# A change to a kernel

A Trainium2 kernel in raw Bass. Each change is traced through the code before it is run; then its result is given, and at the end why.

## The inputs

From the reference program:

~~~python
kernel_name = 'mk_xattn_ffn_d1_seqx_r4_4ace4d'
~~~

The reference program's inputs, by name, type and shape:

~~~text
x: float32 [32, 100, 256]
ctx_768: float32 [32, 361, 192]
L0_xattn_ln1_g: float32 [256]
L0_xattn_ln1_b: float32 [256]
L0_xattn_ln2_g: float32 [192]
L0_xattn_ln2_b: float32 [192]
L0_xattn_Wq: float32 [256, 256]
L0_xattn_bq: float32 [256]
L0_xattn_Wk: float32 [192, 256]
L0_xattn_bk: float32 [256]
L0_xattn_Wv: float32 [192, 256]
L0_xattn_bv: float32 [256]
L0_xattn_Wo: float32 [256, 256]
L0_xattn_bo: float32 [256]
L0_ffn_ws1: float32 [256, 256]
L0_ffn_bs1: float32 [256]
L0_ffn_ws2: float32 [256, 256]
L0_ffn_bs2: float32 [256]
L0_ffn_We1: float32 [31, 256, 256]
L0_ffn_Be1: float32 [31, 256]
L0_ffn_We2: float32 [31, 256, 256]
L0_ffn_Be2: float32 [31, 256]
L0_ffn_Wr: float32 [256, 31]
L0_ffn_br: float32 [31]
~~~

## The kernel

This version passes the check below. Parts that the changes do not touch are left out, as marked.

~~~python
import concourse.bass as bass
from concourse import mybir
from contextlib import ExitStack
F32 = mybir.dt.float32
BF16 = mybir.dt.bfloat16
I32 = mybir.dt.int32
U32 = mybir.dt.uint32
ALU = mybir.AluOpType
ACT = mybir.ActivationFunctionType
AX = mybir.AxisListType
P = 128
B, LQ, LK = 32, 100, 361
D1, D2, E = 256, 192, 256
NE, TOP = 31, 3
INTER = 256
# ... lines 16 to 20 left out
TOKENS = B * LQ
TILES = TOKENS // P
S_E = 8
CAP = TOKENS + P
ROUTED_TILES = (TOKENS * TOP - NE) // P + NE
LIST_END = TOKENS + NE * CAP
FULL_FIRST = (TOKENS * TOP - NE * (P - 1) + P - 1) // P
REC = NE + 8
RQ = D2 + 1
# ... lines 30 to 38 stand in the diff
        self.fixed = isinstance(j, int)
    def back(self, k):
        return At(self.j, self.r - k, self.n)
    def count(self, k=0):
        assert self.r + k >= 0
        return self.r + k if self.fixed else self.j * self.n + (self.r + k)
    def has(self, k):
        assert self.fixed or self.r >= k
        return self.r >= k
    def slot(self, m):
        return self.r % m
    def turn(self, m, k=0):
        assert self.r // m + k >= 0
        return self.r // m + k if self.fixed else self.j * (self.n // m) + (self.r // m + k)
def alone(eng):
    eng.nop(nofuse=True)
def walk(eng, step, lo, hi, n, head=0, tail=0):
# ... lines 56 to 59 left out
    with eng.Fori(0, passes) as j:
        for r in range(lo + head, lo + head + n):
            step(At(j, r, n))
    for i in range(lo + head + n * passes, hi):
# ... lines 64 to 70 stand in the diff
def ends(i):
    return LAST.index(i) if i in LAST else None
ALONE = [t for t in range(TILES) if LAST[t] + 5 >= B]
def batch(i):
    return i if 0 <= i < B else None
def ended(i):
# ... lines 77 to 83 stand in the diff
    with stack:
        def sb(name, shape, dt=F32):
            return stack.enter_context(nc.sbuf_tensor(name, shape, dt))
        def ring(n, name, shape, dt=F32):
            return [sb(f"{name}{i}", shape, dt) for i in range(n)]
        def two(name, shape, dt=F32):
# ... lines 90 to 96 stand in the diff
        w2_all = sb("w2_all", [P, NE + 1, 2 * D1])
        tok = sb("tok", [P, 2, TOKENS])
        b1_all = sb("b1_all", [P, NE + 1, 2])
        b2_all = sb("b2_all", [P, 4, D1])
        ident = sb("ident", [P, P])
        ones, tri = sb("ones", [P, P], BF16), sb("tri", [P, P], BF16)
# ... lines 103 to 109 stand in the diff
        bank = [stack.enter_context(nc.psum_tensor(f"bank{i}", [P, 512], F32)) for i in range(8)]
        wqt_s, wo_s, bo_s, wk_aug, wv_aug, rows_s = (
# ... lines 112 to 115 left out
        over = {1: [w1_all[:, EARLY1:NE, :].rearrange("p e n -> p (e n)"), 0],
                2: [w2_all[:, EARLY2:NE, :].rearrange("p e n -> p (e n)"), 0]}
        def lend(which, parts, width):
            area, at = over[which]
            over[which][1] += width
            assert over[which][1] <= area.shape[1], (which, over[which][1])
            return area[0:parts, at:at + width]
        c_sb = [lend(2, P, 3 * D2).rearrange("p (t d) -> p t d", d=D2) for _ in range(SLOTS)]
# ... lines 124 to 130 stand in the diff
        ones_f = w2_all[:, 16, 0:P]
        cols_s = sb("cols_s", [P, 16])
        g1_s, b1_s, bq_s, bk_s, bv_s = (cols_s[:, 2 * k:2 * k + 2] for k in range(5))
# ... lines 134 to 169 stand in the diff
        z1_ps, q_ps = bank[6][:, 0:2 * P], bank[6][:, 2 * P:4 * P]
        attn_ps = bank[7][:, 0:OW]
        down_ps = [bank[0][:, 0:D1], bank[1][:, 0:D1]]
        up_ps = [bank[2][:, 0:2 * P], bank[3][:, 0:2 * P]]
        tile_ps = [bank[4][:, 0:2 * P], bank[5][:, 0:2 * P]]
        last_ps = [bank[k][:, 0:D1] for k in (4, 5, 6, 7, 1, 0)]
        count_ps, table_ps = bank[4][:, 0:NE], bank[5][:, 0:3 * NT]
        query_weights_in, value_weights_in, cols_in, small_in, made, shared_in, expert_in = sems(
            "query_weights_in", "value_weights_in", "cols_in", "small_in", "made", "shared_in", "expert_in")
        router_in, router_ready, fold_t_made, fold_t_ready, router_made, x_dev_made, x_part_made, parts_read = sems(
# ... lines 180 to 187 stand in the diff
            "aug_ready", "folds_made", "fold_q_ready", "qs_ready", "folds_ready", "dve_chain", "ctx_stat6", "x_stat6", "ctx_stats",
# ... lines 189 to 195 left out
        (h_transposed, h_t_copied, logit_sum, top_vals, neg_made, top_idx, idx_float, picks_made, mask_made,
         msum_made, meta_made, rank_made, slot_sum, slot_picks, slots_made, rsum_made, gates_made) = sems(
            "h_transposed", "h_t_copied", "logit_sum", "top_vals", "neg_made", "top_idx", "idx_float",
# ... lines 199 to 237 stand in the diff
            return eng.value_load(table[0:1, col:col + 1, t.r:t.r + 1].rearrange("a b c -> a (b c)"),
                                  min_val=0 if col == 0 else TOKENS, max_val=top)
        def rated_wait(eng, t):
            if t in ALONE:
                eng.wait_ge(resid_rstd, ALONE.index(t) + 1)
            else:
# ... lines 244 to 251 stand in the diff
            def load_ctx(b):
# ... lines 253 to 255 left out
                sp.dma_start(c_sb[b % SLOTS], ctx_t[b].rearrange("p (t d) -> p t d", d=D2)).then_inc(c_in[b % SLOTS], 16)
            def load_x(t):
# ... lines 258 to 264 stand in the diff
            load_ctx(0)
            sp.dma_start(wv_aug[:, :, 0:D2], wvt.rearrange("(c p) e -> p c e", p=P)).then_inc(value_weights_in, 16)
# ... lines 267 to 270 left out
            def step(i):
# ... lines 272 to 274 left out
                    load_x(starts(i + 4))
# ... lines 276 to 285 stand in the diff
                    sp.dma_start(w2_all[:, NE, :], w2[NE]).then_inc(shared_in, 16)
                if 1 <= i <= len(w1_order):
                    e = w1_order[i - 1]
                    sp.dma_start(w1_all[:, e, :], w1[e]).then_inc(expert_in, 16)
                if 1 <= i <= len(w2_order):
                    e = w2_order[i - 1]
                    if e == 10:
# ... lines 293 to 346 stand in the diff
                if t.has(XS):
                    sp.wait_ge(y_made, t.count(S_E + 1 - XS))
                alone(sp)
                first = table_entry(sp, t, 1, LIST_END)
# ... lines 351 to 355 left out
            sp.wait_ge(pads_out, (len(PADS_SP) + 1) * 16)
# ... lines 357 to 373 stand in the diff
            n = [0]
            def const(ins):
                n[0] += 1
                ins.then_inc(made, 1)
                return n[0]
# ... lines 379 to 398 left out
            const(pool.iota(iota_slot[:, :], pattern=[[CAP, NE]], base=TOKENS, channel_multiplier=0,
# ... lines 400 to 431 stand in the diff
                    pool.wait_ge(mask_made, t + 1)
                    if t >= 1:
# ... lines 434 to 439 stand in the diff
                    pool.wait_ge(slots_made, t + 1)
                    pool.wait_ge(meta_made, t + 1)
                    alone(pool)
                    for k in range(TOP):
                        pool.indirect_dma_start(xs, bass.IndirectOffsetOnAxis(ap=slot[s4][:, k:k + 1], axis=0),
                                                h_sb[s4][:, :], None).then_inc(scattered[s4], 16)
            pool.wait_ge(made, MADE)
# ... lines 447 to 467 stand in the diff
        @block.scalar
        def _(act):
            act.dma_start(cols_s[:, :], cols).then_inc(cols_in, 16)
            act.dma_start(rows_s.rearrange("p c n -> p (c n)"), rows.partition_broadcast(P)).then_inc(cols_in, 16)
# ... lines 472 to 486 left out
            def step(i):
# ... lines 488 to 511 left out
                if t is not None:
# ... lines 513 to 515 left out
                    if t >= 2:
                        act.wait_ge(gates_made, t - 1)
                    alone(act)
# ... lines 519 to 525 stand in the diff
                    act.activation(tok[:, 0, of_batch(b)], mix_ps, ACT.Copy)
# ... lines 527 to 546 left out
                if t is not None:
                    act.wait_ge(h_transposed, t + 1)
                    act.activation(tok[:, :, cut(t)], h_ps.rearrange("p (c q) -> p c q", c=2), ACT.Copy).then_inc(h_t_copied, 1)
                x = starts(i + 1)
                if x is not None:
# ... lines 552 to 563 stand in the diff
                if u.has(2):
                    act.wait_ge(down_made, u.count(-1))
                for m in range(2):
                    ins = act.activation(up[s][:, m * P:m * P + P], up_ps[s][:, m * P:m * P + P], ACT.Gelu,
# ... lines 568 to 571 left out
            for i in STEPS:
                if i == B + 1:
# ... lines 574 to 579 stand in the diff
            for u in range(2, S_E):
# ... lines 581 to 590 left out
            def routed(t):
                copy_t(t.back(-1))
                e = bass.ds(table_entry(act, t, 0, NE - 1), 1)
# ... lines 594 to 601 stand in the diff
                gelu_shared(S_E + NT + k)
        @block.vector
        def _(dve):
            def step(i):
# ... lines 606 to 608 left out
                if new is not None:
                    dve.wait_ge(c_in[new % SLOTS], (new // SLOTS + 1) * 16)
                    for k in range(3):
# ... lines 612 to 618 stand in the diff
                    dve.tensor_scalar(x_part[m2][:, :], attn_ps[:, RB:RB + NE], x_dev[:, mixed % 8:mixed % 8 + 1], None,
# ... lines 620 to 635 stand in the diff
                    dve.tensor_reduce(negmax[s][:, :], bank[s][0:LQ, 0:LK], AX.X, ALU.max, negate=True).then_inc(rowmax_made, 1)
# ... lines 637 to 646 stand in the diff
                    alone(dve)
                    dve.max(rec[r2][:, NE:NE + 8], rec[r2][:, 0:NE]).then_inc(top_vals, 1)
# ... lines 649 to 672 stand in the diff
                    dve.tensor_copy(h_sb[r4][:, WHO:WHO + TOP], idx8[r2][:, 0:TOP]).then_inc(idx_float, 1)
                if ranked is not None:
                    k2, k4 = ranked % 2, ranked % SLOTS
# ... lines 676 to 685 stand in the diff
                    dve.tensor_tensor(picks[r2][:, :, :], iota_e[:, :].unsqueeze(1).to_broadcast([P, TOP, NE]),
                                      h_sb[r4][:, WHO:WHO + TOP].unsqueeze(2).to_broadcast([P, TOP, NE]),
                                      ALU.is_equal).then_inc(picks_made, 1)
                if ranked is not None:
                    dve.wait_ge(slot_sum, ranked + 1)
                    dve.tensor_tensor(slotp[k2][:, :, :], picks[k2][:, :, :],
                                      slotf[k2][:, :].unsqueeze(1).to_broadcast([P, TOP, NE]),
# ... lines 693 to 699 stand in the diff
                        dve.wait_ge(msum_made, routed - 1)
                        dve.wait_ge(gates_made, routed - 1)
# ... lines 702 to 710 left out
                if new is not None:
                    n2 = new % 2
                    dve.wait_ge(ctx_stat6, new + 1)
                    if new_x is not None:
# ... lines 715 to 729 stand in the diff
                    dve.scalar_tensor_tensor(gates_all[:, ranked, 0:NE], exps[k2][:, :], rsum[k2][:, 0:1], mask[k2][:, :],
# ... lines 731 to 737 stand in the diff
                ins.then_inc(late_steps, 1)
# ... lines 739 to 825 left out
            late(dve.tensor_scalar(row0[0:1, 1, :], table_ps[0:1, NT:2 * NT], float(P), None, ALU.mult))
# ... lines 827 to 832 stand in the diff
                e = table_entry(dve, n, 0, NE - 1)
                if n.has(2):
                    dve.wait_ge(up_made, n.count(S_E - 1))
                dve.tensor_copy(w1b[n.slot(2)][:, :], w1_all[:, bass.ds(e, 1), :].rearrange("p o n -> p (o n)"))\
                   .then_inc(w1_ready, 1)
            def evac(t):
                s, sx = t.slot(2), t.slot(XS)
# ... lines 840 to 866 stand in the diff
            for t in range(NT - 2):
# ... lines 868 to 889 stand in the diff
                pe.wait_ge(x_norm, t + 1)
# ... lines 891 to 1139 left out
            for k, t in enumerate(late_tiles):
                u = S_E + NT + k
                if k + 1 < len(late_tiles):
                    up_shared(u + 1, late_tiles[k + 1])
# ... lines 1144 to 1150 stand in the diff
    import concourse.bacc as bacc
# ... lines 1152 to 1166 left out
    rows = np.zeros(2 * D1, np.float32)
# ... lines 1168 to 1189 left out
~~~

## The check

Each version is built for the chip and then run in the instruction-level simulator with its race detector on. The run must end, and the outputs must be finite and agree with the reference within bounds. A version can fail by a data race, a semaphore race, a deadlock, NaN or inf, wrong values, a read of memory that it has not written, or a refusal by the build. The simulator fills memory that was never written with NaN and refuses most reads of bytes that still belong to an earlier tile. The race detector takes semaphore waits and drains, with what follows from them, as order. Queue order serves between TensorE's matmuls and transposes, except in the row-tile case below; on another engine it does not order a compute instruction's write after an earlier compute instruction's read, whatever the distance. It also counts as data races, when nothing orders them, two engines on one PSUM bank and 32-partition quadrant, reads included; two matmuls from different row tiles of one tiling mode into one bank and quadrant; and two Pool instructions in which different Q7 cores both read or both write the same 16 partitions, the cores being counted from each operand's start partition. A wait on an engine's compute instruction covers its earlier compute instructions. Most reads of SBUF or PSUM bytes last written under another tensor's name are refused, padding included.

## Change 1, to the kernel above

~~~diff
--- before.py
+++ after.py
@@ -30,9 +30,11 @@
 QX = D2C + NE
 RA, RB = D1 + 1, D1 + 1 + NE
 OW = RB + NE
-WHO, EXPS, SUM, TOKEN = D1, D1 + TOP, D1 + 2 * TOP, D1 + 2 * TOP + 1
-ROW = TOKEN + 1
+WHO, EXPS, DST, SUM = D1, D1 + TOP, D1 + 2 * TOP, D1 + 3 * TOP
+ROW = SUM + 1
 SLOTS = 4
+XS = 6
+SPARE = XS * P
 class At:
     def __init__(self, j, r, n):
         self.j, self.r, self.n = j, r, n
@@ -64,7 +66,7 @@
         step(At(0, i, n))
 FIRST = [(P * t) // LQ for t in range(TILES)]
 LAST = [min(B - 1, (P * t + P - 1) // LQ) for t in range(TILES)]
-EARLY1, EARLY2 = 23, 18
+EARLY1, EARLY2 = 24, 18
 GROUPS = [(8, 11), (0, 1), (11, 14), (1, 3), (14, 17), (3, 5), (17, 20), (5, 7), (20, 23), (7, 8), (23, 25)]
 def starts(i):
     return FIRST.index(i) if i in FIRST else None
@@ -77,7 +79,7 @@
     return sum(1 for b in LAST if b <= i)
 def program(nc, x, ctx_t, cols, rows, wqt, wkt, wvt, wo, bo, w1, be1, w2, b2, wr, br, out):
     xs = nc.dram_tensor("expert_rows_in", [LIST_END + P, ROW], F32, kind="Internal").ap()
-    sums = [nc.dram_tensor(f"sum{k}", [TOKENS + P, D1], F32, kind="Internal").ap() for k in range(3)]
+    routed_rows = nc.dram_tensor("routed_rows", [SPARE + TOP * TOKENS, D1], F32, kind="Internal").ap()
     flat_x = x.rearrange("b t d -> (b t) d")
     flat_out = out.rearrange("b t d -> (b t) d")
     stack = ExitStack()
@@ -90,7 +92,6 @@
             return ring(2, name, shape, dt)
         def sems(*names):
             return [stack.enter_context(nc.semaphore(n)) for n in names]
-        XS = 6
         NT = ROUTED_TILES
         W = XS
         w1_all = sb("w1_all", [P, NE + 1, 2 * INTER])
@@ -103,7 +104,9 @@
         gates_all = sb("gates_all", [P, 28, NE + 1])
         gates_t = sb("gates_t", [P, 7, P])
         iota_slot, iota_e, tile_no = sb("iota_slot", [P, NE]), sb("iota_e", [P, NE]), sb("tile_no", [P, 1])
-        token_no = sb("token_no", [P, TILES])
+        spare_no = sb("spare_no", [P, XS])
+        base = sb("base", [P, TILES, D1])
+        shift = sb("shift", [P, 2, 39])
         pad_row = sb("pad_row", [1, NE], I32)
         pad_rows = sb("pad_rows", [P, ROW])
         msum = two("msum", [P, NE], BF16)
@@ -124,7 +127,12 @@
         z1 = [lend(2, P, D1) for _ in range(2)]
         zt0, zt1 = [lend(2, P, LK) for _ in range(2)], [lend(2, D2C, LK) for _ in range(2)]
         z = [lend(2, P, 3 * (D2 + 1)).rearrange("p (t d) -> p t d", d=D2 + 1) for _ in range(SLOTS)]
-        x_sb = [lend(1, P, D1) for _ in range(8)]
+        rec = [lend(1, P, REC) for _ in range(2)]
+        x_part, logit_part, exps, slotf = ([lend(1, P, NE) for _ in range(2)] for _ in range(4))
+        fold_o0, fold_o1 = lend(1, P, OW), lend(1, QX, OW)
+        assert over[1][1] <= 4 * INTER
+        over[1][1] = 4 * INTER
+        x_sb = [base[:, t, :] for t in range(TILES)]
         probs = [lend(1, LQ, LK) for _ in range(2)]
         probs_t = [lend(1, P, 3 * LQ).rearrange("p (t q) -> p t q", q=LQ) for _ in range(2)]
         z1t = [lend(1, P, 2 * P) for _ in range(2)]
@@ -134,36 +142,43 @@
         g2_0, g2_1, b2_0, b2_1 = cols_s[:, 10:11], cols_s[0:D2C, 11:12], cols_s[:, 12:13], cols_s[0:D2B, 13:14]
         bo_c = cols_s[:, 14:16]
         uq = sb("uq", [P, 2])
-        fold_q = sb("fold_q", [P, 2, RQ + NE])
+        w1b_all = sb("w1b_all", [P, 2, 2 * INTER])
+        fold_q = lend(1, P, 2 * (RQ + NE)).rearrange("p (c n) -> p c n", c=2)
+        first = w1b_all.rearrange("p s n -> p (s n)")
+        stats = first[:, 0:39 * 20].rearrange("p (i k n) -> p i k n", k=5, n=4)
+        dst_no = first[:, 780:855].rearrange("p (t k) -> p t k", k=TOP)
+        c6 = [first[:, 855 + 18 * k:873 + 18 * k].rearrange("p (k n) -> p k n", n=6) for k in range(2)]
+        x6, r6 = ([first[:, 891 + 12 * j + 6 * k:897 + 12 * j + 6 * k] for k in range(2)] for j in range(2))
+        br_s = first[:, 915:915 + NE]
+        wr_s = lend(1, P, 2 * NE).rearrange("p (c e) -> p c e", c=2)
         centred = fold_q[:, :, RQ:RQ + NE]
-        fold_o0, fold_o1 = sb("fold_o0", [P, OW]), sb("fold_o1", [QX, OW])
         fold_t = wqt_s[:, :, 0:RQ]
         qs0, qs1 = sb("qs0", [P, 2]), sb("qs1", [QX, 2])
         x_dev = sb("x_dev", [P, 8])
-        x_part, logit_part = two("x_part", [P, NE]), two("logit_part", [P, NE])
-        wr_s, br_s = sb("wr_s", [P, 2, NE]), sb("br_s", [P, NE])
         mhalf, eps_cols = sb("mhalf", [P, 5]), sb("eps_cols", [P, 5])
-        c6, x6, mv, rs = two("c6", [P, 3, 6]), two("x6", [P, 6]), two("mv", [P, 5, 2]), two("rs", [P, 2, 5])
-        r6 = two("r6", [P, 6])
         negmax, negtop, rinv, rsum = two("negmax", [LQ, 1]), two("negtop", [P, 1]), two("rinv", [P, 1]), two("rsum", [P, 1])
-        rec, idx8, exps = two("rec", [P, REC]), two("idx8", [P, 8], U32), two("exps", [P, NE])
-        picks, mask = two("picks", [P, TOP, NE]), two("mask", [P, NE], BF16)
-        slotf, slotp, slot = two("slotf", [P, NE]), two("slotp", [P, TOP, NE]), ring(SLOTS, "slot", [P, TOP], I32)
+        idx8, mask = two("idx8", [P, 8], U32), two("mask", [P, NE], BF16)
+        spread = gates_t[:, 4:7, :].rearrange("p g q -> p (g q)")[:, 0:4 * TOP * NE].rearrange("p (a k e) -> p a k e", k=TOP, e=NE)
+        picks, slotp = [spread[:, k] for k in range(2)], [spread[:, 2 + k] for k in range(2)]
+        slot = ring(SLOTS, "slot", [P, TOP], I32)
         xt = ring(XS, "xt", [P, ROW])
-        y_sb = ring(XS, "y_sb", [P, D1])
-        h_sb, resid = xt[0:SLOTS], y_sb[0:SLOTS]
-        xtt, up, w1b = two("xtt", [P, 2 * P]), two("up", [P, 2 * P]), two("w1b", [P, 2 * INTER])
+        places = [tok[:, k // 4, D1 * (k % 4):D1 * (k % 4 + 1)] for k in range(8)]
+        y_sb, xtt = places[0:XS], places[XS:8]
+        h_sb = xt[0:SLOTS]
+        up = two("up", [P, 2 * P])
+        w1b = [w1b_all[:, k, :] for k in range(2)]
         cnt_i, cnt_s = sb("cnt_i", [P, 2, NE], I32), sb("cnt_s", [P, 2, NE], I32)
-        ntile, cum, below, unit = (sb(n, [P, 2 * NE]) for n in ("ntile", "cum", "below", "unit"))
-        own_full = sb("own_full", [P, NE])
+        ntile, cum, below, unit = (xt[4][:, 2 * NE * k:2 * NE * (k + 1)] for k in range(4))
+        row0 = xt[5][0:1, 0:2 * NT].rearrange("p (k t) -> p k t", k=2)
+        own_full = xt[5][:, 2 * NT:2 * NT + NE]
         tcol = sb("tcol", [P, 8])
         diag = sb("diag", [P, 3, NT], BF16)
-        table, tile_e = sb("table", [1, 2, NT], I32), sb("tile_e", [P, NT])
-        row0 = sb("row0", [1, 2, NT])
+        table, tile_e = sb("table", [1, 2, NT], I32), gates_all.rearrange("p k e -> p (k e)")[:, 0:NT]
         token = ring(XS, "token", [P, 1], I32)
-        own_exp, gate, inverse = two("own_exp", [P, TOP]), two("gate", [P, 1]), two("inverse", [P, 1])
-        part0, part1 = w1_all[:, 0:TILES, 0:D1], w1_all[:, 0:TILES, D1:2 * D1]
-        part2 = w2_all[:, 0:TILES, 0:D1]
+        mine, gate, inverse = two("mine", [P, 2, TOP]), two("gate", [P, 2]), two("inverse", [P, 1])
+        FIRST_ROWS = 20
+        rows1 = w1_all[:, 0:30, :].rearrange("p e n -> p (e n)").rearrange("p (t k n) -> p t k n", k=TOP, n=D1)
+        rows2 = w2_all[:, 0:9, :].rearrange("p e n -> p (e n)")[:, 0:6 * TOP * D1].rearrange("p (t k n) -> p t k n", k=TOP, n=D1)
         zt_ps0, zt_ps1 = bank[2], bank[3]
         probs_ps, rank_ps = bank[4][:, 0:3 * LQ], bank[4][:, 320:320 + NE]
         mix_ps, mix2_ps, h_ps = bank[5][:, 0:LQ], bank[7][:, 384:384 + LQ], bank[5][:, 256:256 + 2 * P]
@@ -180,8 +195,6 @@
             "router_in", "router_ready", "fold_t_made", "fold_t_ready", "router_made", "x_dev_made", "x_part_made", "parts_read")
         x_in = sems(*[f"x_in{s}" for s in range(8)])
         c_in = sems(*[f"c_in{s}" for s in range(SLOTS)])
-        h_out = sems(*[f"h_out{s}" for s in range(SLOTS)])
-        base_out = sems(*[f"base_out{s}" for s in range(SLOTS)])
         scattered = sems(*[f"scattered{s}" for s in range(SLOTS)])
         (aug_ready, folds_made, fold_q_ready, qs_ready, folds_ready, dve_chain, ctx_stat6, x_stat6, ctx_stats, ctx_var, ctx_rstd,
          ctx_norm, x_norm) = sems(
@@ -199,39 +212,33 @@
             "picks_made", "mask_made", "msum_made", "meta_made", "rank_made", "slot_sum", "slot_picks", "slots_made",
             "rsum_made", "gates_made")
         (counts_made, late_steps, pads_ready, pads_out, pool_pads_out, diag_made, table_spread, table_made, gates_transposed,
-         gates_t_copied, spare_ready) = sems(
+         gates_t_copied) = sems(
             "counts_made", "late_steps", "pads_ready", "pads_out", "pool_pads_out", "diag_made", "table_spread", "table_made",
-            "gates_transposed", "gates_t_copied", "spare_ready")
+            "gates_transposed", "gates_t_copied")
         tile_in = sems(*[f"tile_in{s}" for s in range(XS)])
-        added = sems("added0", "added1", "added2")
+        put = sems(*[f"put{s}" for s in range(XS)])
+        base_scaled, first_shifts, last_shifts = sems("base_scaled", "first_shifts", "last_shifts")
         (tile_transposed, tile_t_copied, w1_ready, up_made, act_made, down_made, y_made, token_ready, picked,
          inverse_made, gate_made) = sems(
             "tile_transposed", "tile_t_copied", "w1_ready", "up_made", "act_made", "down_made", "y_made", "token_ready",
             "picked", "inverse_made", "gate_made")
         rows_in = sems(*[f"rows_in{g}" for g in range(len(GROUPS))])
-        third_in = sems(*[f"third_in{g}" for g in range(len(GROUPS))])
-        sum_made, final_made, final_out = sems("sum_made", "final_made", "final_out")
-        MADE = 25
+        shared_added, sum_made, final_out = sems("shared_added", "sum_made", "final_out")
+        MADE = 28
         IDENT_MADE = 4
         LATE = 21
         STEPS = range(-2, B + 5)
+        assert len(STEPS) == 39
         w1_order, w2_order = list(range(EARLY1)), list(range(EARLY2))
-        FILL_STEP = 24
-        EXPERT_DMAS = EARLY1 + EARLY2 + 8
+        FILL_STEP, SHIFT_STEP = 24, 20
+        EXPERT_DMAS = EARLY1 + EARLY2 + 5
         PADS_SP, PADS_POOL = range(0, 20), range(20, NE)
-        final_at, n_final = {}, 0
-        for lo, hi in GROUPS:
-            if lo < S_E:
-                n_final += 1
-                for t in range(lo, hi):
-                    final_at[t] = n_final
-            else:
-                for t in range(lo, hi):
-                    n_final += 1
-                    final_at[t] = n_final
         late_tiles = [t for lo, hi in GROUPS if lo >= S_E for t in range(lo, hi)]
         def cut(t):
             return slice(t * P, t * P + P)
+        def rows_at(lo, hi):
+            assert hi <= FIRST_ROWS or lo >= FIRST_ROWS
+            return rows1[:, lo:hi] if hi <= FIRST_ROWS else rows2[:, lo - FIRST_ROWS:hi - FIRST_ROWS]
         def of_batch(b):
             return slice(b * LQ, b * LQ + LQ)
         def table_entry(eng, t, col, top):
@@ -244,8 +251,8 @@
                 eng.wait_ge(ctx_rstd, LAST[t] + 6)
         def pad_start(eng, e):
             return eng.value_load(pad_row[0:1, e:e + 1], min_val=TOKENS, max_val=LIST_END - P)
-        def adds(t, back=0):
-            return t.turn(3, 1 - back // 3) * 16
+        def st(i):
+            return stats[:, i + 2, :, :]
         block = stack.enter_context(nc.Block())
         @block.sync
         def _(sp):
@@ -258,7 +265,7 @@
                 if t >= 8:
                     sp.wait_ge(resid_made, t - 7)
                     alone(sp)
-                sp.dma_start(x_sb[t % 8], flat_x[cut(t), :]).then_inc(x_in[t % 8], 16)
+                sp.dma_start(x_sb[t], flat_x[cut(t), :]).then_inc(x_in[t % 8], 16)
             sp.dma_start(wk_aug[:, :, 0:D2], wkt.rearrange("(c p) e -> p c e", p=P)).then_inc(query_weights_in, 16)
             sp.dma_start(wqt_s[:, :, :], wqt.rearrange("(c p) e -> p c e", p=P)).then_inc(query_weights_in, 16)
             load_x(0)
@@ -276,10 +283,6 @@
                 if i == FILL_STEP:
                     sp.wait_ge(made, MADE)
                     alone(sp)
-                    sp.dma_start(sums[2].rearrange("(k p) n -> p k n", p=P),
-                                 pad_rows[:, 0:D1].unsqueeze(1).to_broadcast([P, TILES + 1, D1])).then_inc(spare_ready, 16)
-                    for k in range(2):
-                        sp.dma_start(sums[k][TOKENS:TOKENS + P, :], pad_rows[:, 0:D1]).then_inc(spare_ready, 16)
                     sp.dma_start(xs[LIST_END:LIST_END + P, :], pad_rows[:, :]).then_inc(pads_out, 16)
                 if i == FILL_STEP + 2:
                     sp.dma_start(w1_all[:, NE, :], w1[NE]).then_inc(shared_in, 16)
@@ -293,54 +296,37 @@
                         sp.wait_ge(folds_ready, 2)
                         alone(sp)
                     sp.dma_start(w2_all[:, e, :], w2[e]).then_inc(expert_in, 16)
-                t = ends(i - 5)
-                if t is not None:
-                    sp.wait_ge(h_made, t + 1)
-                    alone(sp)
-                    sp.dma_start(sums[0][cut(t), :], resid[t % SLOTS][:, :]).then_inc(base_out[t % SLOTS], 16)
-                    sp.dma_start(sums[1][cut(t), :], h_sb[t % SLOTS][:, 0:D1]).then_inc(h_out[t % SLOTS], 16)
             def late1(lo, hi):
                 sp.dma_start(w1_all[:, lo:hi, :], w1[lo:hi].rearrange("e p n -> p e n")).then_inc(expert_in, 16)
             def late2(lo, hi):
                 sp.dma_start(w2_all[:, lo:hi, :], w2[lo:hi].rearrange("e p n -> p e n")).then_inc(expert_in, 16)
             def late_weights(i):
-                if i == B - 3:
-                    sp.wait_ge(resid_made, 20)
-                    alone(sp)
-                    late1(24, 25)
                 if i == B - 1:
                     sp.wait_ge(ctx_norm, B)
                     alone(sp)
                     late2(18, 22)
-                    sp.wait_ge(resid_made, 22)
-                    alone(sp)
-                    late1(25, 26)
                 if i == B + 1:
                     sp.wait_ge(scores_made, B)
                     sp.wait_ge(x_transposed, TILES)
                     alone(sp)
                     late2(22, 26)
-                    sp.wait_ge(resid_made, 24)
-                    alone(sp)
-                    late1(26, 27)
                 if i == B + 2:
                     sp.wait_ge(mix_made, B)
                     sp.wait_ge(q_made, TILES)
                     alone(sp)
                     late2(26, 31)
-                    late1(27, 31)
+                    late1(26, 31)
             for i in STEPS:
                 step(i)
                 late_weights(i)
-            sp.wait_ge(resid_made, TILES)
+            sp.wait_ge(gates_made, TILES)
             alone(sp)
-            late1(23, 24)
+            late1(24, 26)
             def pad(e):
                 sp.dma_start(xs[bass.ds(pad_start(sp, e), P), :], pad_rows[:, :]).then_inc(pads_out, 16)
             sp.wait_ge(pads_ready, 1)
             for s in range(SLOTS):
                 sp.wait_ge(scattered[s], len(range(s, TILES, SLOTS)) * TOP * 16)
-                sp.wait_ge(h_out[s], len(range(s, TILES, SLOTS)) * 16)
             sp.wait_ge(table_made, 1)
             def load(t):
                 s = t.slot(XS)
@@ -357,17 +343,19 @@
             sp.wait_ge(pool_pads_out, len(PADS_POOL) * 16)
             for t in range(FULL_FIRST, NT):
                 load(At(0, t, W))
-            for s in range(3):
-                sp.wait_ge(added[s], len(range(s, NT, 3)) * 16)
-            def rows_of(dram, lo, hi):
-                return dram[lo * P:hi * P, :].rearrange("(k p) n -> p k n", p=P)
+            for s in range(XS):
+                sp.wait_ge(put[s], len(range(s, NT, XS)) * 16)
             for g, (lo, hi) in enumerate(GROUPS):
-                sp.dma_start(part0[:, lo:hi, :], rows_of(sums[0], lo, hi)).then_inc(rows_in[g], 16)
-                sp.dma_start(part1[:, lo:hi, :], rows_of(sums[1], lo, hi)).then_inc(rows_in[g], 16)
-                sp.dma_start(part2[:, lo:hi, :], rows_of(sums[2], lo, hi)).then_inc(third_in[g], 16)
+                rows = routed_rows[SPARE + TOP * lo * P:SPARE + TOP * hi * P, :]
+                sp.dma_start(rows_at(lo, hi).rearrange("p t k n -> p t (k n)"),
+                             rows.rearrange("(t p k) n -> p t (k n)", p=P, k=TOP)).then_inc(rows_in[g], 16)
             for g, (lo, hi) in enumerate(GROUPS):
-                sp.wait_ge(final_made, final_at[hi - 1])
-                sp.dma_start(rows_of(flat_out, lo, hi), part0[:, lo:hi, :]).then_inc(final_out, 16)
+                if lo < S_E:
+                    sp.wait_ge(sum_made, TOP * g + TOP)
+                else:
+                    sp.wait_ge(shared_added, late_tiles.index(hi - 1) + 1)
+                alone(sp)
+                sp.dma_start(flat_out[lo * P:hi * P, :].rearrange("(t p) n -> p t n", p=P), base[:, lo:hi, :]).then_inc(final_out, 16)
             sp.wait_ge(final_out, len(GROUPS) * 16)
         @block.gpsimd
         def _(pool):
@@ -400,32 +388,33 @@
                             allow_small_or_imprecise_dtypes=True))
             const(pool.iota(tile_no[:, :], pattern=[[0, 1]], base=0, channel_multiplier=1,
                             allow_small_or_imprecise_dtypes=True))
-            const(pool.memset(pad_rows[:, 0:SUM], 0.0))
+            const(pool.memset(pad_rows[:, 0:WHO], 0.0))
+            const(pool.memset(pad_rows[:, WHO:EXPS], -1.0))
+            const(pool.memset(pad_rows[:, EXPS:SUM], 0.0))
             const(pool.memset(pad_rows[:, SUM:SUM + 1], 1.0))
-            const(pool.iota(pad_rows[:, TOKEN:TOKEN + 1], pattern=[[0, 1]], base=TOKENS, channel_multiplier=1,
+            const(pool.iota(dst_no.rearrange("p t k -> p (t k)"), pattern=[[TOP * P, TILES], [1, TOP]], base=SPARE, channel_multiplier=TOP,
                             allow_small_or_imprecise_dtypes=True))
-            const(pool.iota(token_no[:, :], pattern=[[P, TILES]], base=0, channel_multiplier=1,
+            const(pool.iota(spare_no[:, :], pattern=[[P, XS]], base=0, channel_multiplier=1,
                             allow_small_or_imprecise_dtypes=True))
+            const(pool.memset(stats[:, :, 3:5, :], 0.0))
             const(pool.memset(gates_all[:, 0:TILES, NE:NE + 1], 1.0))
             k = const(pool.memset(gates_all[:, TILES:28, :], 0.0))
             assert k == MADE, k
             pool.wait_ge(made, MADE)
             alone(pool)
             def step(i):
-                t, b, s = ends(i - 3), batch(i + 2), i % 2
+                t, b, m = ends(i - 3), batch(i + 2), st(i)
                 n = 4 if t is None else 5
                 if b is not None:
                     pool.wait_ge(ctx_stats, b + 1)
-                    if b >= 2:
-                        pool.wait_ge(x_dev_made, sum(1 for f in FIRST if f <= b - 2))
-                    pool.tensor_tensor(rs[s][:, 0, 0:n], mv[s][:, 0:n, 1], eps_cols[:, 0:n], ALU.add).then_inc(ctx_var, 1)
+                    pool.tensor_tensor(m[:, 0:n, 2], m[:, 0:n, 1], eps_cols[:, 0:n], ALU.add).then_inc(ctx_var, 1)
                     pool.wait_ge(ctx_var, b + 1)
-                    pool.tensor_tensor(rs[s][:, 1, 0:n], rs[s][:, 0, 0:n], mhalf[:, 0:n], ALU.pow).then_inc(ctx_rstd, 1)
+                    pool.tensor_tensor(m[:, 0:n, 3], m[:, 0:n, 2], mhalf[:, 0:n], ALU.pow).then_inc(ctx_rstd, 1)
                 elif t is not None:
                     pool.wait_ge(resid_stats, t + 1)
-                    pool.tensor_tensor(rs[s][:, 0, 4:5], mv[s][:, 4:5, 1], eps_cols[:, 4:5], ALU.add).then_inc(resid_var, 1)
+                    pool.tensor_tensor(m[:, 4:5, 2], m[:, 4:5, 1], eps_cols[:, 4:5], ALU.add).then_inc(resid_var, 1)
                     pool.wait_ge(resid_var, ALONE.index(t) + 1)
-                    pool.tensor_tensor(rs[s][:, 1, 4:5], rs[s][:, 0, 4:5], mhalf[:, 4:5], ALU.pow).then_inc(resid_rstd, 1)
+                    pool.tensor_tensor(m[:, 4:5, 3], m[:, 4:5, 2], mhalf[:, 4:5], ALU.pow).then_inc(resid_rstd, 1)
                 t = ends(i - 4)
                 if t is not None and t < TILES - 1:
                     s = t % 2
@@ -434,6 +423,11 @@
                         pool.wait_ge(rank_made, t)
                         pool.wait_ge(msum_made, t)
                     pool.tensor_tensor(msum[1 - s][:, :], msum[s][:, :], mask[s][:, :], ALU.add).then_inc(msum_made, 1)
+                if i == SHIFT_STEP:
+                    pool.tensor_scalar(shift[:, 0, 0:18], stats[:, 0:18, 4, 3], 1.0, None, ALU.add).then_inc(first_shifts, 1)
+                    pool.tensor_tensor(shift[:, 1, 0:18], stats[:, 0:18, 4, 0], stats[:, 0:18, 4, 3], ALU.mult).then_inc(first_shifts, 1)
+                    pool.wait_ge(first_shifts, 2)
+                    pool.tensor_scalar(shift[:, 1, 0:18], shift[:, 1, 0:18], -1.0, None, ALU.mult).then_inc(first_shifts, 1)
                 t = ends(i - 5)
                 if t is not None:
                     s4 = t % SLOTS
@@ -447,21 +441,15 @@
             for i in STEPS:
                 step(i)
             pool.wait_ge(pads_ready, 1)
-            for s in range(SLOTS):
-                pool.wait_ge(base_out[s], len(range(s, TILES, SLOTS)) * 16)
-                pool.wait_ge(h_out[s], len(range(s, TILES, SLOTS)) * 16)
-            pool.wait_ge(spare_ready, 48)
-            def add(t):
-                s, sx = t.slot(3), t.slot(XS)
+            def put_rows(t):
+                sx = t.slot(XS)
                 pool.wait_ge(token_ready, t.count(1))
                 pool.wait_ge(y_made, t.count(S_E + 1))
-                if t.has(3):
-                    pool.wait_ge(added[s], adds(t, 3))
                 alone(pool)
-                pool.indirect_dma_start(sums[s], bass.IndirectOffsetOnAxis(ap=token[sx][:, 0:1], axis=0),
-                                        y_sb[sx][:, :], None, compute_op=ALU.add).then_inc(added[s], 16)
+                pool.indirect_dma_start(routed_rows, bass.IndirectOffsetOnAxis(ap=token[sx][:, 0:1], axis=0),
+                                        y_sb[sx], None).then_inc(put[sx], 16)
             for t in range(NT):
-                add(At(0, t, W))
+                put_rows(At(0, t, W))
                 if t % 3 == 1 and t // 3 < len(PADS_POOL):
                     e = PADS_POOL[t // 3]
                     pool.dma_start(xs[bass.ds(pad_start(pool, e), P), :], pad_rows[:, :]).then_inc(pool_pads_out, 16)
@@ -519,7 +507,7 @@
                     act.activation(exps[s][:, :], rec[s][:, 0:NE], ACT.Exp, bias=negtop[s][:, 0:1],
                                    accum_out=h_sb[s4][:, SUM:SUM + 1])
                     act.activation(h_sb[s4][:, EXPS:EXPS + TOP], rec[s][:, NE:NE + TOP], ACT.Exp, bias=negtop[s][:, 0:1])
-                    act.activation(h_sb[s4][:, TOKEN:TOKEN + 1], token_no[:, t:t + 1], ACT.Copy).then_inc(meta_made, 1)
+                    act.activation(h_sb[s4][:, DST:DST + TOP], dst_no[:, t, :], ACT.Copy).then_inc(meta_made, 1)
                 b = batch(i - 2)
                 if b is not None:
                     act.wait_ge(mix1_made, b + 1)
@@ -552,12 +540,16 @@
                     act.wait_ge(ctx_rstd, i + 2)
                     if x >= 8:
                         act.wait_ge(x_part_made, x - 7)
-                    met = rs[(i + 1) % 2]
-                    act.activation(x_dev[:, x % 8:x % 8 + 1], met[:, 0, 3:4], ACT.Copy, scale=met[:, 1, 3:4]).then_inc(x_dev_made, 1)
+                    met = st(i - 1)
+                    act.activation(x_dev[:, x % 8:x % 8 + 1], met[:, 3, 2:3], ACT.Copy, scale=met[:, 3, 3:4]).then_inc(x_dev_made, 1)
                 t = ends(i - 4)
                 if t is not None:
                     act.wait_ge(top_vals, t + 1)
                     act.activation(negtop[t % 2][:, :], rec[t % 2][:, NE:NE + 1], ACT.Copy, scale=-1.0).then_inc(neg_made, 1)
+            def scale_base(t):
+                i = LAST[t] + 5
+                act.activation(base[:, t, :], base[:, t, :], ACT.Identity, bias=shift[:, 1, i:i + 1],
+                               scale=shift[:, 0, i:i + 1]).then_inc(base_scaled, 1)
             def gelu(u, e):
                 s = u.slot(2)
                 act.wait_ge(up_made, u.count(1))
@@ -574,6 +566,11 @@
                     act.wait_ge(gates_transposed, 4)
                     act.activation(gates_t[:, 0:4, :].rearrange("p g q -> p (g q)"), bank[6][:, :], ACT.Copy).then_inc(gates_t_copied, 1)
                 step(i)
+                if SHIFT_STEP + 2 <= i < SHIFT_STEP + 2 + S_E:
+                    t = i - SHIFT_STEP - 2
+                    act.wait_ge(first_shifts, 3)
+                    act.wait_ge(h_made, t + 1)
+                    scale_base(t)
                 if i == B + 1:
                     gelu_shared(0)
                     gelu_shared(1)
@@ -594,8 +591,12 @@
                 gelu(t.back(-S_E), e)
             act.wait_ge(table_made, 1)
             copy_t(At(0, 0, W))
+            act.wait_ge(last_shifts, 2)
+            act.wait_ge(h_made, TILES)
             for t in range(NT - 1):
                 routed(At(0, t, W))
+                if t % 2 == 1 and S_E + t // 2 < TILES:
+                    scale_base(S_E + t // 2)
             t = At(0, NT - 1, W)
             gelu(t.back(-S_E), bass.ds(table_entry(act, t, 0, NE - 1), 1))
             for k in range(len(late_tiles)):
@@ -612,7 +613,7 @@
                         ins = dve.bn_stats(c6[new % 2][:, k, :], c_sb[new % SLOTS][:, k, :])
                     ins.then_inc(ctx_stat6, 1)
                 if mixed is not None:
-                    m2, m4 = mixed % 2, mixed % SLOTS
+                    m2 = mixed % 2
                     dve.wait_ge(attn_made, mixed + 1)
                     dve.reciprocal(rinv[m2][:, :], attn_ps[:, D1:D1 + 1]).then_inc(rinv_made, 1)
                     dve.wait_ge(x_dev_made, mixed + 1)
@@ -620,16 +621,14 @@
                                       ALU.mult).then_inc(x_part_made, 1)
                 if mixed is not None:
                     dve.wait_ge(rinv_made, mixed + 1)
-                    if mixed >= SLOTS:
-                        dve.wait_ge(base_out[m4], (mixed // SLOTS) * 16)
-                    dve.scalar_tensor_tensor(resid[m4][:, :], attn_ps[:, 0:D1], rinv[m2][:, 0:1], x_sb[mixed % 8], ALU.mult,
+                    dve.scalar_tensor_tensor(base[:, mixed, :], attn_ps[:, 0:D1], rinv[m2][:, 0:1], x_sb[mixed], ALU.mult,
                                              ALU.add).then_inc(resid_made, 1)
                     dve.wait_ge(x_part_made, mixed + 1)
                     dve.scalar_tensor_tensor(logit_part[m2][:, :], attn_ps[:, RA:RA + NE], rinv[m2][:, 0:1], x_part[m2][:, :],
                                              ALU.mult, ALU.add).then_inc(parts_read, 1)
                 if mixed is not None:
                     dve.wait_ge(resid_made, mixed + 1)
-                    dve.bn_stats(r6[m2][:, :], resid[m4][:, :]).then_inc(resid_stat6, 1)
+                    dve.bn_stats(r6[m2][:, :], base[:, mixed, :]).then_inc(resid_stat6, 1)
                 if rated is not None:
                     s = rated % 2
                     dve.wait_ge(scores_made, rated + 1)
@@ -637,10 +636,9 @@
                 if routed is not None:
                     r2, r4 = routed % 2, routed % SLOTS
                     rated_wait(dve, routed)
-                    rp = (i - 1) % 2
                     if routed >= 2:
                         dve.wait_ge(meta_made, routed - 1)
-                    dve.scalar_tensor_tensor(rec[r2][:, 0:NE], logit_part[r2][:, :], rs[rp][:, 1, 4:5], br_s[:, :], ALU.mult,
+                    dve.scalar_tensor_tensor(rec[r2][:, 0:NE], logit_part[r2][:, :], st(i - 1)[:, 4, 3:4], br_s[:, :], ALU.mult,
                                              ALU.add).then_inc(logit_sum, 1)
                 if routed is not None:
                     dve.wait_ge(logit_sum, routed + 1)
@@ -649,24 +647,23 @@
                 if mixed is not None:
                     dve.wait_ge(resid_stat6, mixed + 1)
                     alone(dve)
-                    dve.bn_aggr(mv[i % 2][:, 4, :], r6[m2][:, :]).then_inc(resid_stats, 1)
+                    dve.bn_aggr(st(i)[:, 4, 0:2], r6[m2][:, :]).then_inc(resid_stats, 1)
                 if routed is not None:
                     dve.wait_ge(top_vals, routed + 1)
                     alone(dve)
                     dve.max_index(idx8[r2][:, :], rec[r2][:, NE:NE + 8], rec[r2][:, 0:NE]).then_inc(top_idx, 1)
                 if met is not None:
-                    s, s4 = met % 2, met % SLOTS
+                    s4 = met % SLOTS
                     dve.wait_ge(ctx_rstd, met + 1)
                     if met >= SLOTS:
                         dve.wait_ge(mix_made, met + 1 - SLOTS)
                     for k in range(3):
-                        ins = dve.tensor_scalar(z[s4][:, k, 0:D2], c_sb[s4][:, k, :], mv[s][:, k, 0:1],
-                                                rs[s][:, 1, k:k + 1], ALU.subtract, ALU.mult)
+                        ins = dve.tensor_scalar(z[s4][:, k, 0:D2], c_sb[s4][:, k, :], st(i - 1)[:, k, 0:1],
+                                                st(i - 1)[:, k, 3:4], ALU.subtract, ALU.mult)
                     ins.then_inc(ctx_norm, 1)
                 if routed is not None:
                     if routed >= SLOTS:
                         o = routed - SLOTS
-                        dve.wait_ge(h_out[r4], (o // SLOTS + 1) * 16)
                         dve.wait_ge(scattered[r4], (o // SLOTS + 1) * 16 * TOP)
                         dve.wait_ge(h_transposed, o + 1)
                     dve.wait_ge(top_idx, routed + 1)
@@ -676,10 +673,9 @@
                     dve.wait_ge(rank_made, ranked + 1)
                     dve.tensor_tensor(slotf[k2][:, :], rank_ps, iota_slot[:, :], ALU.add).then_inc(slot_sum, 1)
                 if met_x is not None:
-                    s = met % 2
                     if met_x >= 2:
                         dve.wait_ge(x_transposed, met_x - 1)
-                    dve.tensor_scalar(z1[met_x % 2], x_sb[met_x % 8], mv[s][:, 3, 0:1], rs[s][:, 1, 3:4],
+                    dve.tensor_scalar(z1[met_x % 2], x_sb[met_x], st(i - 1)[:, 3, 0:1], st(i - 1)[:, 3, 3:4],
                                       ALU.subtract, ALU.mult).then_inc(x_norm, 1)
                 if routed is not None:
                     dve.wait_ge(idx_float, routed + 1)
@@ -693,7 +689,7 @@
                                       ALU.mult).then_inc(slot_picks, 1)
                 if new_x is not None:
                     dve.wait_ge(x_in[new_x % 8], (new_x // 8 + 1) * 16)
-                    dve.bn_stats(x6[new_x % 2][:, :], x_sb[new_x % 8]).then_inc(x_stat6, 1)
+                    dve.bn_stats(x6[new_x % 2][:, :], x_sb[new_x]).then_inc(x_stat6, 1)
                 if routed is not None:
                     dve.wait_ge(picks_made, routed + 1)
                     if routed >= 2:
@@ -715,15 +711,15 @@
                         dve.wait_ge(x_stat6, new_x + 1)
                     alone(dve)
                     if new_x is not None:
-                        dve.bn_aggr(mv[n2][:, 3, :], x6[new_x % 2][:, :])
+                        dve.bn_aggr(st(i)[:, 3, 0:2], x6[new_x % 2][:, :])
                     for k in range(3):
-                        ins = dve.bn_aggr(mv[n2][:, k, :], c6[n2][:, k, :])
+                        ins = dve.bn_aggr(st(i)[:, k, 0:2], c6[n2][:, k, :])
                     ins.then_inc(ctx_stats, 1)
                 if ranked is not None:
                     dve.wait_ge(meta_made, ranked + 1)
                     dve.reciprocal(rsum[k2][:, :], h_sb[k4][:, SUM:SUM + 1]).then_inc(rsum_made, 1)
                 if routed is not None:
-                    dve.tensor_scalar(h_sb[r4][:, 0:D1], resid[r4][:, :], mv[rp][:, 4, 0:1], rs[rp][:, 1, 4:5], ALU.subtract,
+                    dve.tensor_scalar(h_sb[r4][:, 0:D1], base[:, routed, :], st(i - 1)[:, 4, 0:1], st(i - 1)[:, 4, 3:4], ALU.subtract,
                                       ALU.mult).then_inc(h_made, 1)
                 if ranked is not None:
                     dve.wait_ge(rsum_made, ranked + 1)
@@ -731,7 +727,8 @@
                                              ALU.mult, ALU.mult).then_inc(gates_made, 1)
             def evac_shared(u):
                 dve.wait_ge(down_made, u + 1)
-                dve.tensor_copy(tok[:, :, cut(u)], down_ps[u % 2].rearrange("p (c q) -> p c q", c=2)).then_inc(y_made, 1)
+                dve.wait_ge(base_scaled, u + 1)
+                dve.tensor_tensor(base[:, u, :], base[:, u, :], down_ps[u % 2], ALU.add).then_inc(y_made, 1)
             steps = [0]
             def late(ins):
                 steps[0] += 1
@@ -827,6 +824,7 @@
             late(dve.tensor_tensor(table[0:1, 1, :], row0[0:1, 0, :], row0[0:1, 1, :], ALU.add))
             late(dve.tensor_copy(table[0:1, 0, :], table_ps[0:1, 2 * NT:3 * NT]))
             dve.nop(nofuse=True).then_inc(table_made, 1)
+            dve.wait_ge(gates_transposed, 7)
             late(dve.tensor_copy(tile_e[:, :], table_ps[:, 2 * NT:3 * NT]))
             assert steps[0] == LATE, steps[0]
             def fetch_w1(n):
@@ -840,27 +838,33 @@
                 dve.wait_ge(down_made, t.count(S_E + 1))
                 dve.wait_ge(inverse_made, t.count(1))
                 dve.wait_ge(gate_made, t.count(1))
-                dve.tensor_scalar(y_sb[sx][:, :], down_ps[s], gate[s][:, 0:1], inverse[s][:, 0:1], ALU.mult,
+                dve.tensor_scalar(y_sb[sx], down_ps[s], gate[s][:, 0:1], inverse[s][:, 0:1], ALU.mult,
                                   ALU.mult).then_inc(y_made, 1)
             def tile(t, more=True):
                 s, sx = t.slot(2), t.slot(XS)
                 dve.wait_ge(tile_in[sx], t.turn(XS, 1) * 16)
-                if t.has(XS):
-                    dve.wait_ge(added[t.slot(3)], adds(t, XS))
-                dve.tensor_copy(token[sx][:, :], xt[sx][:, TOKEN:TOKEN + 1]).then_inc(token_ready, 1)
-                dve.scalar_tensor_tensor(own_exp[s][:, :], xt[sx][:, WHO:WHO + TOP], tile_e[:, t.r:t.r + 1],
-                                         xt[sx][:, EXPS:EXPS + TOP], ALU.is_equal, ALU.mult).then_inc(picked, 1)
+                own_rows = xt[sx][:, EXPS:EXPS + 2 * TOP].rearrange("p (a k) -> p a k", k=TOP)
+                dve.scalar_tensor_tensor(mine[s][:, :, :], xt[sx][:, WHO:WHO + TOP].unsqueeze(1).to_broadcast([P, 2, TOP]),
+                                         tile_e[:, t.r:t.r + 1], own_rows, ALU.is_equal, ALU.mult).then_inc(picked, 1)
                 dve.reciprocal(inverse[s][:, :], xt[sx][:, SUM:SUM + 1]).then_inc(inverse_made, 1)
+                dve.wait_ge(picked, t.count(1))
+                dve.tensor_reduce(gate[s][:, :], mine[s][:, :, :], AX.X, ALU.add).then_inc(gate_made, 1)
                 if more:
                     fetch_w1(t.back(-2))
-                dve.wait_ge(picked, t.count(1))
-                dve.tensor_reduce(gate[s][:, :], own_exp[s][:, :], AX.X, ALU.add).then_inc(gate_made, 1)
+                dve.wait_ge(gate_made, t.count(1))
+                if t.has(XS):
+                    dve.wait_ge(put[sx], t.turn(XS) * 16)
+                dve.tensor_tensor(token[sx][:, :], gate[s][:, 1:2], spare_no[:, sx:sx + 1], ALU.max).then_inc(token_ready, 1)
                 evac(t)
+            dve.wait_ge(ctx_rstd, B)
+            dve.wait_ge(resid_rstd, len(ALONE))
+            dve.tensor_scalar(shift[:, 0, 18:39], stats[:, 18:39, 4, 3], 1.0, None, ALU.add).then_inc(last_shifts, 1)
+            dve.scalar_tensor_tensor(shift[:, 1, 18:39], stats[:, 18:39, 4, 0], -1.0, stats[:, 18:39, 4, 3],
+                                     ALU.mult, ALU.mult).then_inc(last_shifts, 1)
             for u in range(4, S_E - 2):
                 evac_shared(u)
             dve.wait_ge(expert_in, 16 * EXPERT_DMAS)
-            for s in range(SLOTS):
-                dve.wait_ge(base_out[s], len(range(s, TILES, SLOTS)) * 16)
+            dve.wait_ge(last_shifts, 2)
             for u in range(S_E - 2, S_E):
                 fetch_w1(At(0, u - S_E + 2, W))
                 evac_shared(u)
@@ -868,22 +872,21 @@
                 tile(At(0, t, W))
             for t in range(NT - 2, NT):
                 tile(At(0, t, W), more=False)
+            dve.wait_ge(base_scaled, TILES)
+            def add_late(k):
+                t = late_tiles[k]
+                dve.wait_ge(down_made, S_E + NT + k + 1)
+                dve.tensor_tensor(base[:, t, :], base[:, t, :], last_ps[k % 6], ALU.add).then_inc(shared_added, 1)
             for g, (lo, hi) in enumerate(GROUPS):
-                dve.wait_ge(rows_in[g], 32)
-                dve.tensor_tensor(part0[:, lo:hi, :], part0[:, lo:hi, :], part1[:, lo:hi, :], ALU.add).then_inc(sum_made, 1)
-                dve.wait_ge(sum_made, 2 * g + 1)
-                dve.wait_ge(third_in[g], 16)
-                dve.tensor_tensor(part0[:, lo:hi, :], part0[:, lo:hi, :], part2[:, lo:hi, :], ALU.add).then_inc(sum_made, 1)
-                dve.wait_ge(sum_made, 2 * g + 2)
-                if lo < S_E:
-                    rows = part0[:, lo:hi, :].rearrange("p k (c q) -> p k c q", c=2)
-                    dve.tensor_tensor(rows, rows, tok[:, :, lo * P:hi * P].rearrange("p c (k q) -> p k c q", q=P),
-                                      ALU.add).then_inc(final_made, 1)
-                else:
+                dve.wait_ge(rows_in[g], 16)
+                for k in range(TOP):
+                    if k > 0:
+                        dve.wait_ge(sum_made, TOP * g + k)
+                    dve.tensor_tensor(base[:, lo:hi, :], base[:, lo:hi, :], rows_at(lo, hi)[:, :, k, :], ALU.add).then_inc(sum_made, 1)
+                if lo >= S_E:
+                    dve.wait_ge(sum_made, TOP * g + TOP)
                     for t in range(lo, hi):
-                        k = late_tiles.index(t)
-                        dve.wait_ge(down_made, S_E + NT + k + 1)
-                        dve.tensor_tensor(part0[:, t, :], part0[:, t, :], last_ps[k % 6], ALU.add).then_inc(final_made, 1)
+                        add_late(late_tiles.index(t))
         @block.tensor
         def _(pe):
             def turn_x(t):
@@ -1144,7 +1147,7 @@
                 if k in (4, 5):
                     pe.wait_ge(y_made, S_E + NT - 5 + k)
                 if k >= 6:
-                    pe.wait_ge(final_made, final_at[late_tiles[k - 6]])
+                    pe.wait_ge(shared_added, k - 5)
                 down_shared(u, t, last_ps[k % 6])
 def kernel(**inputs):
     import numpy as np
~~~

### Trace

1. Hunks in order.
 - Constants: DST (3 columns) replaces TOKEN, so ROW goes from 264 to 266. XS and SPARE=768 are global.
 - EARLY1 becomes 24.
 - DRAM: `routed_rows` replaces `sums`.
 - SBUF: new `spare_no`, `base`, `shift`. `rec`, `x_part`, `fold_o0/1`, `fold_q` and `wr_s` move into `w1_all`. `stats`, `dst_no`, `c6`, `x6`, `r6`, `br_s` move into `w1b_all`. `picks`/`slotp` move into `gates_t`, `y_sb`/`xtt` into `tok`, `ntile`..`own_full` into `xt[4]`/`xt[5]`, `tile_e` into `gates_all`.
 - Semaphores: h_out, base_out, added, spare_ready, third_in, final_made go. put0..5, base_scaled, first_shifts, last_shifts, shared_added come. MADE is 28.
 - SP: no sums traffic; late weights and row loads regrouped.
 - Pool: statistics in `stats`, shifts at step 20, plain scatter instead of accumulate.
 - ACT: dst copy, `scale_base`.
 - DVE: base in place, `mine`/token, final adds.
 - PE: waits shared_added.

2. Lent space in w1_all[24:31], 7*512=3584 floats. rec is 78, four pairs are 248, fold_o 2*319=638, total 964, under the assert's 1024. Then probs 722, probs_t 600, z1t 512, fold_q 448, wr_s 62 bring the end to 3368. That fits. The first 1024 are experts 24 and 25, loaded after `sp.wait_ge(gates_made, TILES)`, which covers DVE's uses of rec, x_part and slotf, and through attn_made and meta_made those of PE and ACT. Experts 26 to 30 load after mix_made B and q_made TILES, the last readers of probs_t and z1t.

3. EXPERT_DMAS: 24+18 early, then late2 three times and late1(26,31), late1(24,26) make 5. The constant agrees. MADE: one memset becomes three (+2), two iotas replace two, and stats adds one: 25+3=28.

4. Stats indices. DVE writes `st(i)`, row i+2, new=i+2; Pool uses the same row at step i. `met` reads st(i-1) = row met. mixed at step LAST+3 gives row LAST+5; routed reads it one step later. `scale_base` uses LAST[t]+5: tile 0 row 6, tile 7 row 15, tile 24 row 36 of 39. Rows 0:18 come from Pool at step 20, and tile 9 uses row 17. Tile 10 (LAST 14) has row 19, from DVE's shifts. Unwritten k=3,4 entries are zeroed by memset.

5. Could that memset race with DVE's first `dve.bn_aggr(st(i)[:, 3, 0:2], ...)` at step -2? The printed DVE lines wait c_in, x_in, x_stat6 and ctx_stat6 only, none of which Pool raises. The loop that calls step, and anything before it, lies in left-out lines, so a wait on `made` there cannot be confirmed or denied. This is a real open point. From the second use on, ctx_rstd orders DVE after Pool's `pool.wait_ge(made, MADE)`.

6. w1b over stats: the first fetch_w1 writes columns 0:512, the second 512:1024. Before them DVE waits ctx_rstd B, resid_rstd and last_shifts 2. The last wait covers DVE's own reads; meta_made covers ACT's dst_no reads, x_dev_made its statistics reads. Pool's first shifts precede its ctx_rstd B. No reader remains.

7. Values of the shift: 1+rstd and -mean*rstd give resid+h, which is what sums[0]+sums[1] held. ACT waits first_shifts 3 and h_made before rewriting base, so the bn_stats and h reads are over. Tiles 8 to 24 are scaled at routed t=1,3,..,33, after last_shifts 2.

8. tok aliases: y_sb is tok[:,0,0:1024] and tok[:,1,0:512]; xtt is tok[:,1,512:1024]. These are tokens 0..1023, the 8 early shared tiles. ACT passes gelu(u), with `act.wait_ge(up_made, u.count(1))`, for shared units before copy_t(0), so their ups are done; late tiles start at column 1024. y_sb is first written after a routed down_made.

9. xt[4]/xt[5]: 4*62=248 and 210+31=241 columns, both within 266. SP loads them only after table_made. The increment rides on a nop; whether `late` waits on late_steps before it is left out. tile_e (105 columns) is written over gates_all after gates_transposed 7, that is all 28/4 groups. spread takes 372 of 384 columns in gates_t groups 4:7; the ACT copy of those groups is left out, but the printed copy at step B+1 touches only 0:4.

10. Destination rows. The iota gives 768+384t+3p+k. For a real row one expert matches, so the sum is exactly its destination, below 2^24. A pad row has WHO -1, so both sums are 0, and max with spare_no gives s*128+p below 768, unique in a DMA. All 9600 rows get written.

11. put, t=0: no wait. t=6: slot 0, waits put[0]>=16, before both token and y_sb are rewritten. t=104: slot 2, turn 17, 272. SP waits each total. Spare-row rewrites in DRAM are ordered through the same token wait. Nothing in this loop waits on a later tile, so no cycle shows.

12. DVE neighbours in tile(): `mine[s]` is rewritten after gate_made of t-1, which covers the reduce of t-2. inverse and gate of t-2 are read by evac t-2, ahead of gate_made of t-1, which is waited. The removed `added` wait is replaced by put.

13. Final rows: rows1 is 20*768=15360=30*512; rows2 needs 5*768 of 4608. No group crosses tile 20. Index NE is untouched. In each group every in-place add after the first waits the previous sum_made; before add_late DVE waits sum_made 3g+3. PE k=6 waits shared_added 1, raised by add_late(0), whose down is k=0. SP outputs wait the last add. Base tiles 0..7 were added to by DVE earlier, and rows_in follows all y_made.

14. Space in bytes: w1/w2/tok/base 182272; b1, b2, ident, ones, tri 5376; gates 7168; xt 6384; w1b and up 6144; subtotal 207344. Pad, shift, iota and msum tensors add about 1900 and the remaining small ones about 2522, near 211770. The Trainium skill gives about 208 KiB (212992) usable. It fits narrowly if the left-out lines only slice and padding is small.

15. Weighing. Indices, counts and values agree. The riskiest new access is the stats memset against DVE's first aggregate, closed only by an unseen wait on `made`; for later uses ctx_rstd closes it. Space comes next. With no fault proven on the printed lines, the forecast is that it passes, a data race being the main alternative.

Verdict before the run: it passes the check (chance of passing: 66 in 100).

### Result

The version passed the check. It also gave the right result on a Trainium2 chip.

## Why change 1 passed

A near version read memory that it had not written, or went out of bounds:

~~~text
RuntimeError: Attempt to read data for sbuf tensor w1b_all (id: 28) accessed memory that's partially uninitialized
~~~

From that version to this one:

~~~diff
--- before.py
+++ after.py
@@ -397,5 +397,5 @@
             const(pool.iota(spare_no[:, :], pattern=[[P, XS]], base=0, channel_multiplier=1,
                             allow_small_or_imprecise_dtypes=True))
-            const(pool.memset(stats[:, :, 4, :], 0.0))
+            const(pool.memset(stats[:, :, 3:5, :], 0.0))
             const(pool.memset(gates_all[:, 0:TILES, NE:NE + 1], 1.0))
             k = const(pool.memset(gates_all[:, TILES:28, :], 0.0))
~~~

The place most likely to break is the Pool read `m[:, 0:n, 1]` with `m = st(i)`. Its `n` is at least 4, so group 3 is read for every batch. DVE fills group 3 only under `if new_x is not None:`, through `dve.bn_aggr(st(i)[:, 3, 0:2], ...)`.

`FIRST` is 0, 1, 2, 3, 5, ...: 25 of the 32 batches start a tile, 7 do not. The first without one is batch 4, at step 2, row 4. There the add reads `stats[:, 4, 3, 1]`, which nothing but `const(pool.memset(stats[:, :, 3:5, :], 0.0))` writes.

The near version cleared only group 4, and its message names a partly uninitialized read of `w1b_all`, the tensor under `stats`. The message does not name the instruction; the add at step 2 is the likely one.

The older kernel had the same conditional write, but `mv` had two slots. Batches 0 and 1 both start tiles, so each slot's group 3 was written first and later held stale but written data. Giving every step its own row removed that reuse.

Clearing group 4 serves the shift reads `stats[:, 0:18, 4, 3]` and `stats[:, 18:39, 4, 3]`, which also cover rows without a finished tile.

The rule, a read of unwritten bytes such as this one is refused, comes from the stated check and the message.

The trace in hindsight. The forecast was right. Step 4 holds the deciding fact, "Unwritten k=3,4 entries are zeroed by memset", but in one clause: it names neither the four-wide Pool read nor batch 4, the first without a tile start. Step 15 ranked the order of that memset against DVE's first aggregate as the main risk, while the near version failed on the memset's extent.

The counts 964, 3368, 28, 5, 372, 272 and 207344 all recompute.

Steps 5, 9 and 14 rested partly on left-out lines. The simulator pass settles for the checker that no race was found at the first aggregate or around `table_made`, and the build settles that the space fits. The wait that orders the memset is still not printed.

To carry over. When a reused two-slot buffer becomes one row per step, list the fields written only under a condition and compare them with the widest unconditional read. Where such a field is read in a row whose condition failed, that row needs its own initial write, since an earlier use of the slot no longer supplies one.
